# Second PSUM bank for the last part of the attention output, with the tail of the softmax-sum, value and projection steps reordered

A Trainium2 kernel in raw Bass, reviewed for correctness before it was run.

## The reference

~~~python
import numpy as np
import jax
import jax.numpy as jnp
def _softmax(x, axis=-1):
    return jax.nn.softmax(x, axis=axis)
def _gelu(x):
    return jax.nn.gelu(x, approximate=True)
def _silu(x):
    return jax.nn.silu(x)
def _sigmoid(x):
    return jax.nn.sigmoid(x)
def _layernorm(x, axis=-1, eps=1e-05):
    m = jnp.mean(x, axis=axis, keepdims=True)
    v = jnp.var(x, axis=axis, keepdims=True)
    return (x - m) / jnp.sqrt(v + eps)
def _scatter_add(tgt, idx, src, axis=0):
    return tgt.at[idx].add(src)
def _segment_sum(src, seg, n):
    return jax.ops.segment_sum(src, seg, n)
kernel_name = 'mk_perceiver_d1_seqx_r4_c975f2'
def setup_inputs(seed: int=0):
    np.random.seed(seed)
    _w = jnp.asarray
    def _rec_inputs():
        import jax
        import jax.numpy as jnp
        _rk = jax.random.key(seed)
        x = -0.0003929 + 0.9999 * jax.random.normal(jax.random.fold_in(_rk, 1), (1, 256, 256), jnp.float32)
        _lenS = 256 - jax.random.randint(jax.random.fold_in(_rk, 7), (1,), 0, max(1, 256 // 4) + 1, jnp.int32)
        _lenS2 = 4096 - jax.random.randint(jax.random.fold_in(_rk, 8), (1,), 0, max(1, 4096 // 4) + 1, jnp.int32)
        _ctx_1024P = jax.random.normal(jax.random.fold_in(_rk, 11), (1, 16, 256), jnp.float32)
        _ctx_1024c = jax.random.dirichlet(jax.random.fold_in(_rk, 511), 0.3 * jnp.ones((16,), jnp.float32), (1, 4096))
        _ctx_1024t = jnp.einsum('bsk,bkd->bsd', _ctx_1024c, _ctx_1024P)
        _ctx_1024t = _ctx_1024t * jax.lax.rsqrt(jnp.mean(jnp.square(_ctx_1024t)) + 1e-12) * 0.953939
        ctx_1024 = 2.81802e-05 + 1.00001 * (_ctx_1024t + 0.3 * jax.random.normal(jax.random.fold_in(_rk, 611), (1, 4096, 256), jnp.float32))
        return (x, ctx_1024)
    x, ctx_1024 = _rec_inputs()
    def _L0_xattn_setup():
        import jax, jax.numpy as jnp
        import numpy as np
        B, SQ, SV, D = (8, 512, 512, 256)
        key = jax.random.key(seed)
        kq, kv = jax.random.split(key)
        query = jax.random.normal(kq, (B, SQ, D), dtype=jnp.float32)
        value = jax.random.normal(kv, (B, SV, D), dtype=jnp.float32)
        return {'query': query, 'value': value}
    _L0_xattn_all = _L0_xattn_setup()
    _L0_xattn_in = {k: v for k, v in _L0_xattn_all.items() if k in ()}
    del _L0_xattn_all
    def _L0_attn_setup():
        import math
        import jax, jax.numpy as jnp
        import numpy as np
        N_EMBD = 256
        N_HEAD = 16
        HEAD_DIM = N_EMBD // N_HEAD
        def alibi_slopes(n_heads):
            start = 2.0 ** (-2.0 ** (-(math.log2(n_heads) - 3)))
            return np.array([start * start ** i for i in range(n_heads)], dtype=np.float32)
        key = jax.random.key(seed)
        k1, k2, k3 = jax.random.split(key, 3)
        B, T, C = (2, 512, N_EMBD)
        x = jax.random.normal(k1, (B, T, C), dtype=jnp.float32)
        w_attn = jax.random.normal(k2, (3 * C, C), dtype=jnp.float32) * (1.0 / math.sqrt(C))
        w_proj = jax.random.normal(k3, (C, C), dtype=jnp.float32) * (1.0 / math.sqrt(C))
        return {'x': x, 'w_attn': w_attn, 'w_proj': w_proj}
    _L0_attn_all = _L0_attn_setup()
    _L0_attn_in = {k: v for k, v in _L0_attn_all.items() if k in ('w_attn', 'w_proj')}
    del _L0_attn_all
    def _L0_ffn_setup():
        import jax, jax.numpy as jnp
        import numpy as np
        B, T, C, H, E = (4, 512, 256, 512, 8)
        CAPACITY_FACTOR = 1.0
        key = jax.random.key(seed)
        ks = jax.random.split(key, 5)
        scale = 0.02
        return {'x': jax.random.normal(ks[0], (B, T, C), dtype=jnp.float32), 'Wg': jax.random.normal(ks[1], (E, C), dtype=jnp.float32) * scale, 'W1': jax.random.normal(ks[2], (E, H, C), dtype=jnp.float32) * scale, 'W2': jax.random.normal(ks[3], (E, C, H), dtype=jnp.float32) * scale, 'W3': jax.random.normal(ks[4], (E, H, C), dtype=jnp.float32) * scale}
    _L0_ffn_all = _L0_ffn_setup()
    _L0_ffn_in = {k: v for k, v in _L0_ffn_all.items() if k in ('Wg', 'W1', 'W2', 'W3')}
    del _L0_ffn_all
    return {'x': x, 'ctx_1024': ctx_1024, 'L0_attn_w_attn': _L0_attn_in['w_attn'], 'L0_attn_w_proj': _L0_attn_in['w_proj'], 'L0_ffn_Wg': _L0_ffn_in['Wg'], 'L0_ffn_W1': _L0_ffn_in['W1'], 'L0_ffn_W2': _L0_ffn_in['W2'], 'L0_ffn_W3': _L0_ffn_in['W3']}
def reference(x, ctx_1024, L0_attn_w_attn, L0_attn_w_proj, L0_ffn_Wg, L0_ffn_W1, L0_ffn_W2, L0_ffn_W3):
    import jax
    import jax.numpy as jnp
    def _L0_xattn_ref(query, value):
        import jax, jax.numpy as jnp
        import numpy as np
        B, SQ, SV, D = (8, 512, 512, 256)
        scores = jnp.einsum('bqd,bkd->bqk', query, value)
        distribution = jax.nn.softmax(scores, axis=-1)
        attention = jnp.einsum('bqk,bkd->bqd', distribution, value)
        return attention
    def _L0_attn_ref(x, w_attn, w_proj):
        import math
        import jax, jax.numpy as jnp
        import numpy as np
        N_EMBD = 256
        N_HEAD = 16
        HEAD_DIM = N_EMBD // N_HEAD
        def alibi_slopes(n_heads):
            start = 2.0 ** (-2.0 ** (-(math.log2(n_heads) - 3)))
            return np.array([start * start ** i for i in range(n_heads)], dtype=np.float32)
        B, T, C = x.shape
        H, D = (N_HEAD, HEAD_DIM)
        qkv = x @ w_attn.T
        q, k, v = jnp.split(qkv, 3, axis=-1)
        q = q.reshape(B, T, H, D).transpose(0, 2, 1, 3)
        k = k.reshape(B, T, H, D).transpose(0, 2, 1, 3)
        v = v.reshape(B, T, H, D).transpose(0, 2, 1, 3)
        att = jnp.einsum('bhqd,bhkd->bhqk', q, k) * (1.0 / math.sqrt(D))
        pos = jnp.arange(T)
        rel = pos[None, :] - pos[:, None]
        slopes = jnp.asarray(alibi_slopes(H))[:, None, None]
        causal = rel <= 0
        bias = jnp.where(causal, slopes * rel, -jnp.inf)
        att = att + bias[None]
        att = jax.nn.softmax(att, axis=-1)
        y = jnp.einsum('bhqk,bhkd->bhqd', att, v)
        y = y.transpose(0, 2, 1, 3).reshape(B, T, C)
        return y @ w_proj.T
    def _L0_ffn_ref(x, Wg, W1, W2, W3):
        import jax, jax.numpy as jnp
        import numpy as np
        B, T, C, H, E = (4, 512, 256, 512, 8)
        CAPACITY_FACTOR = 1.0
        b, t, c = x.shape
        e = Wg.shape[0]
        n = b * t
        capacity = max(1, int(CAPACITY_FACTOR * n / e))
        x_flat = x.reshape(n, c)
        scores = (x_flat @ Wg.T).T
        top_vals, token_idx = jax.lax.top_k(scores, capacity)
        token_w = jax.nn.softmax(top_vals, axis=-1)
        xg = x_flat[token_idx]
        h = jax.nn.silu(jnp.einsum('eic,ehc->eih', xg, W1)) * jnp.einsum('eic,ehc->eih', xg, W3)
        y = jnp.einsum('eih,ech->eic', h, W2) * token_w[..., None]
        out = jnp.zeros_like(x_flat).at[token_idx.reshape(-1)].add(y.reshape(-1, c))
        return out.reshape(b, t, c)
    x = x + _L0_xattn_ref(_layernorm(x, axis=-1), ctx_1024)
    x = x + _L0_attn_ref(_layernorm(x, axis=-1), L0_attn_w_attn, L0_attn_w_proj)
    x = x + _L0_ffn_ref(_layernorm(x, axis=-1), L0_ffn_Wg, L0_ffn_W1, L0_ffn_W2, L0_ffn_W3)
    return x
_drawn_inputs = setup_inputs
def setup_inputs(seed=0):
    import zlib
    import numpy as np
    out = dict(_drawn_inputs(seed))
    spreads = {}
    factors = {'L0_ffn_Wg': 8.0, 'L0_ffn_W1': 8.0, 'L0_ffn_W2': 8.0, 'L0_ffn_W3': 8.0}
    for name, (base, spread) in spreads.items():
        noise = np.random.default_rng([zlib.crc32(name.encode()), seed]).standard_normal(out[name].shape)
        drawn = base * np.exp(spread * noise) if base else spread * noise
        out[name] = jnp.asarray(drawn.astype(out[name].dtype))
    for name, factor in factors.items():
        out[name] = (out[name] * factor).astype(out[name].dtype)
    return out
~~~

## The kernel before

This version passed the check below.

Parts that the change does not touch are left out, as marked.

~~~python
from contextlib import ExitStack
import concourse.bass as bass
import concourse.mybir as mybir
FP32 = mybir.dt.float32
FP32R = mybir.dt.float32r
ALU = mybir.AluOpType
ACT = mybir.ActivationFunctionType
AX = mybir.AxisListType
P = 128
T, C, S = 256, 256, 4096
TB, KC = T // P, C // P
CH = 512
NCH = S // CH
L = NCH - 1
NT = CH // P
NH, HD = 16, 16
NG = NH // 4
HPT = P // HD
E, H, CAP = 8, 512, 32
KH = H // P
EG = E // 4
EPS = 1e-5
MASKED = -1e30
TAKEN = -3e38
SLOPES = [2.0 ** (-0.5 * (h + 1)) for h in range(NH)]
# ... lines 26 to 29 left out
NU = 3 * NG
def parts(p):
    return (p, 0, TB) if p < NG - 1 else (NG - 1, p - NG + 1, p - NG + 2)
def build(nc, x, ctx_t, ctx_v, w_qkv, w_proj, w_gate, w_up, w_down, out):
    es = ExitStack()
    with es:
        def sb(name, shape, dtype=FP32):
            return es.enter_context(nc.sbuf_tensor(name, shape, dtype))
# ... lines 38 to 41 left out
        def sem(name):
            return es.enter_context(nc.semaphore(name))
        x_sb = sb("x_sb", [P, TB, C])
        v_sb = sb("v_sb", [P, NCH, NT, C])
        wqkv_sb = sb("wqkv_sb", [P, KC, 3 * C])
        wproj_sb = sb("wproj_sb", [P, NG, C])
        wg_sb = sb("wg_sb", [P, KC, E])
        wup_sb = sb("wup_sb", [P, E, 2, KC, H])
# ... lines 50 to 64 left out
        shrink = sb("shrink", [P, TB, NCH])
        rowsum = sb("rowsum", [P, TB, NCH])
        denom = sb("denom", [P, TB])
        rdenom = sb("rdenom", [P, TB])
        acc = sb("acc", [P, TB, C])
        q_hi = sb("q_hi", [P, KC, T], FP32R)
        q_lo = sb("q_lo", [P, KC, T], FP32R)
        k_hi = sb("k_hi", [P, 2, KC, CH], FP32R)
        k_lo = sb("k_lo", [P, 2, KC, CH], FP32R)
        v_hi = sb("v_hi", [P, 2, NT, C], FP32R)
        v_lo = sb("v_lo", [P, 2, NT, C], FP32R)
        p_hi = sb("p_hi", [P, TB, NT, P], FP32R)
        p_lo = sb("p_lo", [P, TB, NT, P], FP32R)
        before_up = [wup_sb[:, 4:8].rearrange("p e w k h -> p (e w k h)"), 0]
        before_dn = [wdn_sb[:, 4:8].rearrange("p e k c -> p (e k c)"), 0]
        over_v = [v_sb[:, :, :, :].rearrange("p i n c -> p (i n c)"), 0]
        bias = carve(before_up, NH * 3 * P, "p (h k) -> p h k", h=NH)
        probs = before_up[0][:, before_up[1]:before_up[1] + TB * CH].rearrange("p (b k) -> p b k", b=TB)
        biased = carve(before_up, 3 * 512, "p (s k) -> p s k", s=3)
        aprobsT = carve(before_dn, 2 * 4 * 3 * P, "p (s h m q) -> p s h m q", s=2, h=4, m=3)
        y_T = carve(before_dn, NG * T, "p (g t) -> p g t", g=NG)
        kM = carve(over_v, NH * T, "p (h k) -> p h k", h=NH)
        k_plain = carve(over_v, 2 * T, "p (m t) -> p m t", m=2)
        vpad = carve(over_v, TB * NH * 32, "p (k h d) -> p k h d", k=TB, h=NH)
        aprobs = carve(over_v, 3 * 512, "p (s k) -> p s k", s=3)
        q_T = carve(over_v, 2 * T, "p (m t) -> p m t", m=2)
        nmax = sb("nmax", [P, NU, 4])
        asum = sb("asum", [P, NG, TB, 4])
        rsum = sb("rsum", [P, TB, 4])
        rwide = sb("rwide", [P, TB, 4, 32])
        r_T = sb("r_T", [P, T])
        rel = sb("rel", [P, 3 * P])
        scores = sb("scores", [E, T])
        work = sb("work", [E, T])
        top = sb("top", [E, CAP])
        negtop = sb("negtop", [E, 1])
        expd = sb("expd", [E, T])
        taken = sb("taken", [E, T])
        place = sb("place", [E, 2, T])
        wsum = sb("wsum", [E, 1])
        pw = sb("pw", [P, TB * E])
        over_v[1] = 0
        xn_hi, xn_lo = (q[:, :, :].rearrange("p k t -> p (k t)").rearrange("p (b c) -> p b c", b=TB)
                        for q in (q_hi, q_lo))
        onehot = p_hi[:, 0].rearrange("p n q -> p (n q)").rearrange("p (b n) -> p b n", b=TB)
        weighted = carve(over_v, TB * E * CAP, "p (b n) -> p b n", b=TB)
        scatter = carve(over_v, EG * TB * P, "p (g b t) -> p g b t", g=EG, b=TB)
        xg_T = carve(over_v, KC * E * CAP, "p (k n) -> p k n", k=KC)
        act = carve(over_v, EG * H, "p (g h) -> p g h", g=EG)
        h_T = carve(over_v, EG * KH * P, "p (g k n) -> p g k n", g=EG, k=KH)
        y_e = carve(over_v, EG * C, "p (g c) -> p g c", g=EG)
        x_out = carve(over_v, TB * C, "p (b c) -> p b c", b=TB)
        banks = [es.enter_context(nc.psum_tensor(f"bank{i}", [P, 512], FP32)) for i in range(8)]
        s_bank, t_bank, o_bank = banks[0:2], banks[4:6], banks[6:8]
        ln_ps = [banks[2 + b][:, 0:C].rearrange("p (k t) -> p k t", k=KC) for b in range(TB)]
        k_ps, q_ps = ([banks[i][:, 0:C].rearrange("p (m t) -> p m t", m=2) for i in pair] for pair in ((1, 6), (0, 5)))
        v_ps = [banks[i][:, 0:C] for i in (4, 7)]
        as_bank = [banks[0], banks[1], banks[6]]
        at_bank = [banks[7], banks[2]]
        y_ps = banks[4][:, 0:T]
        r_ps = banks[4][:, T:2 * T]
        proj_ps = [banks[3][:, 0:C], banks[5][:, 0:C]]
        router_ps = banks[0][0:E, 0:T]
        place_ps = [banks[1][:, 0:TB * E], banks[4][:, 0:TB * E]]
        xg_ps = [banks[3][:, 0:E * CAP], banks[2][:, 0:E * CAP]]
        scatter_ps = banks[0][:, :].rearrange("p (g b t) -> p g b t", g=EG, b=TB)
        up_ps = [[banks[4], banks[5]], [banks[6], banks[7]]]
        hT_ps = [banks[1], banks[0]]
        down_ps = [banks[2][:, 0:C], banks[3][:, 0:C]]
        moe_ps = [banks[4][:, 0:C], banks[5][:, 0:C]]
        x_loaded = sem("x_loaded")
        first_kT_loaded = sem("first_kT_loaded")
        first_v_loaded = sem("first_v_loaded")
        kT_loaded = sem("kT_loaded")
        v_loaded = sem("v_loaded")
        wqkv_loaded = sem("wqkv_loaded")
        wproj_loaded = sem("wproj_loaded")
        wg_loaded = sem("wg_loaded")
        wup_loaded = [sem(f"wup_loaded{g}") for g in range(EG)]
        wdn_loaded = [sem(f"wdn_loaded{g}") for g in range(EG)]
        out_stored = sem("out_stored")
        const_step = sem("const_step")
        ident_ready = sem("ident_ready")
        power_ready = sem("power_ready")
        consts_ready = sem("consts_ready")
        dve_step = sem("dve_step")
        vareps_ready = sem("vareps_ready")
        rstd_ready = sem("rstd_ready")
        xn_ready = sem("xn_ready")
        xnT_in_psum = sem("xnT_in_psum")
        xnT_ready = sem("xnT_ready")
        scores_ready = sem("scores_ready")
        chunkmax_ready = sem("chunkmax_ready")
        negmax_ready = sem("negmax_ready")
        probs_ready = sem("probs_ready")
        shrink_ready = sem("shrink_ready")
        probsT_in_psum = sem("probsT_in_psum")
        q_hi_ready = sem("q_hi_ready")
        q_lo_ready = sem("q_lo_ready")
        k_hi_ready = sem("k_hi_ready")
        first_k_lo_ready = sem("first_k_lo_ready")
        k_lo_ready = sem("k_lo_ready")
        v_hi_ready = sem("v_hi_ready")
        v_lo_ready = sem("v_lo_ready")
        p_hi_ready = sem("p_hi_ready")
        p_lo_ready = sem("p_lo_ready")
        chunk_out_ready = sem("chunk_out_ready")
        denom_ready = sem("denom_ready")
        acc_ready = sem("acc_ready")
        qkv_in_psum = sem("qkv_in_psum")
        q_ready = sem("q_ready")
        k_plain_ready = sem("k_plain_ready")
        vpad_ready = sem("vpad_ready")
        rel_step = sem("rel_step")
        rel_ready = sem("rel_ready")
        vzero_ready = sem("vzero_ready")
        kM_ready = [sem(f"kM_ready{g}") for g in range(NG)]
        rwide_ready = sem("rwide_ready")
        ascores_ready = sem("ascores_ready")
        biased_ready = sem("biased_ready")
# ... lines 185 to 188 left out
        y_in_psum = sem("y_in_psum")
        y_T_ready = sem("y_T_ready")
        proj_ready = sem("proj_ready")
        router_in_psum = sem("router_in_psum")
# ... lines 193 to 220 left out
        def _(sync):
# ... lines 222 to 236 left out
            sync.dma_start(wdn_sb[:, 0:4], w_down[:, 0:4]).then_inc(wdn_loaded[0], 16)
            sync.wait_ge(aprobs_ready, NU)
            sync.dma_start(wup_sb[:, 4:8], w_up[:, 4:8]).then_inc(wup_loaded[1], 16)
            sync.wait_ge(proj_ready, TB)
# ... lines 241 to 246 left out
        def _(pool):
# ... lines 248 to 297 left out
            pool.wait_ge(v_lo_ready, NCH)
            nc.gpsimd.memset(vpad[:, :, :, HD:2 * HD], 0.0).then_inc(vzero_ready, 1)
            for b in range(TB):
                rstd_of(1, b)
            pool.wait_ge(k_plain_ready, TB)
            pool.wait_ge(consts_ready, 3)
            for g in (1, 3):
                for h in range(4 * g, 4 * g + 4):
                    nc.gpsimd.tensor_scalar(kM[:, h], k_plain[:, h // HPT], headmask[:, h % HPT:h % HPT + 1], None,
                                            ALU.mult).then_inc(kM_ready[g], 1)
            for b in range(TB):
                rstd_of(2, b)
# ... lines 310 to 313 left out
            nc.gpsimd.tensor_tensor(weighted[:, :, :].rearrange("p b (e j) -> p (b e) j", j=CAP),
                                    onehot.rearrange("p b (e j) -> p (b e) j", j=CAP).bitcast(FP32),
                                    pw[:, :].unsqueeze(2).to_broadcast([P, TB * E, CAP]),
                                    ALU.mult).then_inc(weighted_ready, 1)
        @block.vector
        def _(dve):
            steps = [0]
            def step(ins):
                steps[0] += 1
                ins.then_inc(dve_step, 1)
                dve.wait_ge(dve_step, steps[0])
            def norm_stats(b):
                step(nc.vector.bn_stats(stats[:, b], x_sb[:, b]))
                step(nc.vector.bn_aggr(meanvar[:, b], stats[:, b]))
                nc.vector.tensor_scalar(vareps[:, b:b + 1], meanvar[:, b, 1:2], EPS, None,
                                        ALU.add).then_inc(vareps_ready, 1)
            def norm_apply(n, b):
                dve.wait_ge(rstd_ready, TB * n + b + 1)
                nc.vector.tensor_scalar(xn[:, b], x_sb[:, b], meanvar[:, b, 0:1], rstd[:, b:b + 1], ALU.subtract,
                                        ALU.mult).then_inc(xn_ready, 1)
            dve.wait_ge(x_loaded, 16)
            for b in range(TB):
# ... lines 336 to 339 left out
            for k, ready in ((0, first_k_lo_ready), (1, k_lo_ready)):
# ... lines 341 to 343 left out
                dve.wait_ge(q_hi_ready, b + 1)
                cols = slice(b * P, (b + 1) * P)
                nc.vector.tensor_tensor(q_lo[:, :, cols], ln_ps[b], q_hi[:, :, cols].bitcast(FP32),
                                        ALU.subtract).then_inc(q_lo_ready, 1)
            def bias_heads(first, end):
                for h in range(first, end):
                    nc.vector.tensor_scalar(bias[:, h], rel[:, :], SLOPES[h], None, ALU.mult)
            dve.wait_ge(rel_ready, 2)
            bias_heads(0, NB0)
# ... lines 353 to 373 left out
            def next_out(i, b, turn=None, before=None):
# ... lines 375 to 379 left out
                nc.vector.scalar_tensor_tensor(denom[:, b:b + 1], denom[:, b:b + 1], shrink[:, b, bass.ds(i, 1)],
                                               rowsum[:, b, bass.ds(i, 1)], ALU.mult,
                                               ALU.add).then_inc(denom_ready, 1)
                dve.wait_ge(chunk_out_ready, turn + 1)
                dve.wait_ge(acc_ready, before + 1)
                nc.vector.scalar_tensor_tensor(acc[:, b], acc[:, b], shrink[:, b, bass.ds(i, 1)],
                                               o_bank[b][:, 0:C], ALU.mult, ALU.add).then_inc(acc_ready, 1)
            for b in range(TB):
                first_max(b)
# ... lines 389 to 408 left out
            next_max(L, 0)
            lo_of(L - 1, 1)
            next_out(L - 1, 0)
            def add_attention(b, turn):
                dve.wait_ge(denom_ready, turn + 1)
                step(nc.vector.reciprocal(rdenom[:, b:b + 1], denom[:, b:b + 1]))
                dve.wait_ge(acc_ready, turn + 1)
                step(nc.vector.scalar_tensor_tensor(x_sb[:, b], acc[:, b], rdenom[:, b:b + 1], x_sb[:, b], ALU.mult,
                                                    ALU.add))
            lo_of(L, 0)
            next_max(L, 1)
            next_out(L - 1, 1)
            lo_of(L, 1)
            next_out(L, 0)
            add_attention(0, 2 * L)
            norm_stats(0)
            next_out(L, 1)
            norm_apply(1, 0)
            add_attention(1, 2 * L + 1)
            norm_stats(1)
            norm_apply(1, 1)
            bias_heads(NB0, NH)
            dve.wait_ge(k_plain_ready, TB)
            dve.wait_ge(consts_ready, 3)
            def mask_k(g):
                for h in range(4 * g, 4 * g + 4):
                    nc.vector.tensor_scalar(kM[:, h], k_plain[:, h // HPT], headmask[:, h % HPT:h % HPT + 1], None,
                                            ALU.mult).then_inc(kM_ready[g], 1)
            def bias_unit(n):
                g, b, heads, keys = units(n)
                dve.wait_ge(ascores_ready, n + 1)
                if n >= 3:
                    dve.wait_ge(aprobs_ready, n - 2)
                for m, j in enumerate(heads):
                    at = (1 - b) * 2 * P
                    last = nc.vector.tensor_tensor_reduce(
                        out=biased[:, n % 3, m * keys:(m + 1) * keys], in0=as_bank[n % 3][:, m * keys:(m + 1) * keys],
                        in1=bias[:, 4 * g + j, at:at + keys], scale=-1.0, scalar=-MASKED, op0=ALU.add, op1=ALU.min,
                        accum_out=nmax[:, n, m:m + 1])
                last.then_inc(biased_ready, 1)
            def copy_q0(g):
                n = 3 * g
                dve.wait_ge(aprobsT_in_psum, n + 1)
                if g >= 2:
                    dve.wait_ge(y_in_psum, g - 1)
                nc.vector.tensor_copy(aprobsT[:, g % 2, :, 0], at_bank[n % 2][:, :].rearrange(
                    "p (h q) -> p h q", h=4)).then_inc(aprobsT_q0_ready, 1)
            def spread_sums(p):
                g, b0, b1 = parts(p)
                dve.wait_ge(aprobs_ready, 3 * g + (3 if b1 == TB else 1))
                step(nc.vector.reciprocal(rsum[:, b0:b1], asum[:, g, b0:b1]))
                if 0 < p < NG:
                    dve.wait_ge(y_in_psum, p)
                nc.vector.tensor_copy(rwide[:, b0:b1], rsum[:, b0:b1].unsqueeze(3).to_broadcast(
                    [P, b1 - b0, 4, 32])).then_inc(rwide_ready, 1)
            def normalize_y(p):
                g, b0, b1 = parts(p)
                cols = slice(b0 * P, b1 * P)
                dve.wait_ge(y_in_psum, p + 1)
                step(nc.vector.tensor_copy(r_T[:, cols], r_ps[:, cols]))
                nc.vector.tensor_tensor(y_T[:, g, cols], y_ps[:, cols], r_T[:, cols], ALU.mult).then_inc(y_T_ready, 1)
                if p < NG - 1:
                    dve.wait_ge(y_T_ready, p + 1)
            def add_projected(b):
                dve.wait_ge(proj_ready, b + 1)
                step(nc.vector.tensor_tensor(x_sb[:, b], proj_ps[b], x_sb[:, b], ALU.add))
                norm_stats(b)
            mask_k(0)
            for n in range(NU):
                bias_unit(n)
                if n == 1:
                    mask_k(2)
                if n % 3 == 2:
                    copy_q0(n // 3)
                if n >= 3 and n % 3 == 0:
                    spread_sums(n // 3 - 1)
                if n >= 5 and n % 3 == 2:
                    normalize_y(n // 3 - 1)
            spread_sums(NG - 1)
            spread_sums(NG)
            normalize_y(NG - 1)
            add_projected(0)
            normalize_y(NG)
            norm_apply(2, 0)
            add_projected(1)
            norm_apply(2, 1)
            dve.wait_ge(router_in_psum, 1)
            for r in range(CAP // 8):
                best = top[:, 8 * r:8 * r + 8]
                left = router_ps if r == 0 else work[:, :]
                step(nc.vector.max(best, left))
                if r == 0:
                    nc.vector.tensor_scalar(negtop[:, :], top[:, 0:1], -1.0, None, ALU.mult)
                step(nc.vector.match_replace(out=work[:, :], in_to_replace=best, in_values=left, imm_value=TAKEN))
                if r == 0:
                    nc.vector.tensor_copy(scores[:, :], router_ps).then_inc(scores_kept, 1)
            step(nc.vector.tensor_scalar(taken[:, :], work[:, :], TAKEN / 2, None, ALU.is_le))
            step(nc.vector.tensor_tensor_scan(place[:, 0], ones_row[:, :], taken[:, :], 0.0, ALU.mult, ALU.add))
            nc.vector.tensor_tensor(place[:, 0], place[:, 0], taken[:, :], ALU.mult).then_inc(place_ready, 1)
            dve.wait_ge(expd_ready, 1)
            nc.vector.tensor_tensor_reduce(out=expd[:, :], in0=expd[:, :], in1=taken[:, :], scale=1.0, scalar=0.0,
                                           op0=ALU.mult, op1=ALU.add, accum_out=wsum[:, :]).then_inc(wsum_ready, 1)
            dve.wait_ge(place_in_psum, 1)
            for b in range(TB):
                nc.vector.tensor_tensor(onehot[:, b].rearrange("p (e j) -> p e j", j=CAP),
                                        place_ps[0][:, b * E:(b + 1) * E].unsqueeze(2).to_broadcast([P, E, CAP]),
                                        slot_no[:, :].unsqueeze(1).to_broadcast([P, E, CAP]),
                                        ALU.is_equal).then_inc(onehot_ready, 1)
            dve.wait_ge(wsum_ready, 1)
            step(nc.vector.reciprocal(wsum[:, :], wsum[:, :]))
            nc.vector.tensor_scalar(place[:, 1], expd[:, :], wsum[:, :], None, ALU.mult).then_inc(weight_ready, 1)
            dve.wait_ge(place_in_psum, 2)
            nc.vector.tensor_copy(pw[:, :], place_ps[1]).then_inc(pw_ready, 1)
            dve.wait_ge(xg_in_psum, 2)
            nc.vector.tensor_copy(xg_T[:, 1], xg_ps[1]).then_inc(xg1_ready, 1)
            for g in range(EG):
                dve.wait_ge(silu_ready, g + 1)
                dve.wait_ge(up_in_psum, g + 1)
                nc.vector.tensor_tensor(act[:, g], up_ps[g][1][:, :], act[:, g], ALU.mult).then_inc(act_ready, 1)
            for g in range(EG):
                dve.wait_ge(down_in_psum, g + 1)
                nc.vector.tensor_copy(y_e[:, g], down_ps[g]).then_inc(y_e_ready, 1)
            for b in range(TB):
                dve.wait_ge(moe_in_psum, b + 1)
                nc.vector.tensor_tensor(x_out[:, b], moe_ps[b], x_sb[:, b], ALU.add).then_inc(x_final, 1)
        @block.scalar
        def _(act_eng):
            act_e = act_eng
            def norm_T(n, b):
                act_e.wait_ge(xnT_in_psum, TB * n + b + 1)
                nc.scalar.activation(xnT[:, :, b * P:(b + 1) * P], ln_ps[b], ACT.Copy).then_inc(xnT_ready, 1)
            def split_k(i, first=False):
                act_e.wait_ge(first_kT_loaded if first else kT_loaded, 16 if first else i * 16)
                nc.scalar.activation(k_hi[:, i % 2], kT[:, i], ACT.Copy).then_inc(k_hi_ready, 1)
            def split_v(i, first=False):
                act_e.wait_ge(first_v_loaded if first else v_loaded, 16 if first else i * 16)
                nc.scalar.activation(v_hi[:, i % 2], v_sb[:, i], ACT.Copy).then_inc(v_hi_ready, 1)
            split_k(0, True)
# ... lines 547 to 596 left out
            for b in range(TB):
                cols = slice(b * P, (b + 1) * P)
                act_e.wait_ge(qkv_in_psum, 3 * b + 1)
                nc.scalar.activation(k_plain[:, :, cols], k_ps[b], ACT.Copy).then_inc(k_plain_ready, 1)
                if b == 0:
                    norm_T(1, 1)
                act_e.wait_ge(qkv_in_psum, 3 * b + 2)
                nc.scalar.activation(q_T[:, :, cols], q_ps[b], ACT.Copy, scale=HD ** -0.5).then_inc(q_ready, 1)
                act_e.wait_ge(qkv_in_psum, 3 * b + 3)
                nc.scalar.activation(vpad[:, b, :, 0:HD], v_ps[b].rearrange("p (h d) -> p h d", h=NH),
                                     ACT.Copy).then_inc(vpad_ready, 1)
            def exp_unit(n):
# ... lines 609 to 618 left out
            def copy_q1(n):
# ... lines 620 to 623 left out
                nc.scalar.activation(aprobsT[:, g % 2, heads[0]:heads[0] + 2, 1:3],
                                     at_bank[n % 2][:, :].rearrange("p (h m q) -> p h m q", h=2, m=2),
                                     ACT.Copy).then_inc(aprobsT_q1_ready, 1)
            for n in range(NU + 1):
                if n < NU:
                    exp_unit(n)
                if n >= 1 and (n - 1) % 3:
                    copy_q1(n - 1)
            for b in range(TB):
# ... lines 633 to 651 left out
            copy_hidden(1)
        @block.tensor
        def _(pe):
            def norm_T(n, b):
                pe.wait_ge(xn_ready, TB * n + b + 1)
                for k in range(KC):
                    last = nc.tensor.transpose(ln_ps[b][:, k], xn[:, b, k * P:(k + 1) * P], ident[:, :])
                last.then_inc(xnT_in_psum, 1)
            def keep_warm(bank, times):
                for _ in range(times):
                    nc.tensor.matmul(bank[:, 0:P], ident[:, :], ident[:, :], start=True, stop=True)
            pe.wait_ge(ident_ready, 1)
            keep_warm(banks[7], W0)
            norm_T(0, 0)
            norm_T(0, 1)
            keep_warm(banks[7], W1)
            def scores_of(i, b, halves=False):
                pe.wait_ge(first_k_lo_ready if halves else k_lo_ready, 1 if halves else i + 1)
                cols = slice(b * P, (b + 1) * P)
                for k in range(KC):
                    if halves and k:
                        pe.wait_ge(k_lo_ready, 1)
                    nc.tensor.matmul(s_bank[b][:, :], q_hi[:, k, cols], k_hi[:, i % 2, k], start=(k == 0), stop=False)
                    nc.tensor.matmul(s_bank[b][:, :], q_hi[:, k, cols], k_lo[:, i % 2, k], start=False, stop=False)
                    last = nc.tensor.matmul(s_bank[b][:, :], q_lo[:, k, cols], k_hi[:, i % 2, k], start=False,
                                            stop=(k == KC - 1))
                last.then_inc(scores_ready, 1)
            def transpose_of(i, b, first=False):
# ... lines 680 to 682 left out
                for n in range(NT):
                    last = nc.tensor.transpose(t_bank[b][:, n * P:(n + 1) * P], probs[:, b, n * P:(n + 1) * P],
                                               ident[:, :])
                last.then_inc(probsT_in_psum, 1)
            def values_of(i, b, first=False, before=None):
# ... lines 688 to 691 left out
                for n in range(NT):
                    nc.tensor.matmul(o_bank[b][:, 0:C], p_hi[:, b, n], v_hi[:, i % 2, n], start=(n == 0), stop=False)
                    nc.tensor.matmul(o_bank[b][:, 0:C], p_hi[:, b, n], v_lo[:, i % 2, n], start=False, stop=False)
                    last = nc.tensor.matmul(o_bank[b][:, 0:C], p_lo[:, b, n], v_hi[:, i % 2, n], start=False,
                                            stop=(n == NT - 1))
                last.then_inc(chunk_out_ready, 1)
# ... lines 698 to 721 left out
            transpose_of(L - 1, 1)
            values_of(L - 1, 0)
            transpose_of(L, 0)
            scores_of(L, 1)
            values_of(L - 1, 1)
            transpose_of(L, 1)
            values_of(L, 0)
            keep_warm(banks[0], W4)
            values_of(L, 1)
            keep_warm(banks[0], W2)
            norm_T(1, 0)
            pe.wait_ge(wqkv_loaded, 16)
            pe.wait_ge(p_lo_ready, TB * NCH)
            for b in range(TB):
                pe.wait_ge(xnT_ready, b + 1)
                cols = slice(b * P, (b + 1) * P)
                for which, ps in ((1, k_ps), (0, q_ps)):
                    for m in range(2):
                        for k in range(KC):
                            at = which * C + m * P
                            last = nc.tensor.matmul(ps[b][:, m], wqkv_sb[:, k, at:at + P], xnT[:, k, cols],
                                                    start=(k == 0), stop=(k == KC - 1))
                    last.then_inc(qkv_in_psum, 1)
                    if b == 0 and not which:
                        norm_T(1, 1)
                for k in range(KC):
                    last = nc.tensor.matmul(v_ps[b], xnT[:, k, cols], wqkv_sb[:, k, 2 * C:3 * C],
                                            start=(k == 0), stop=(k == KC - 1))
                last.then_inc(qkv_in_psum, 1)
            def scores_unit(n):
                g, b, heads, keys = units(n)
                if n == 0:
                    pe.wait_ge(q_ready, TB)
                if n % 3 == 0:
                    pe.wait_ge(kM_ready[g], 4)
                if n >= 3:
                    pe.wait_ge(biased_ready, n - 2)
                h = 4 * g + heads[0]
                nc.tensor.matmul(as_bank[n % 3][:, :], q_T[:, h // HPT, b * P:(b + 1) * P],
                                 kM[:, h:h + len(heads), 0:keys], start=True, stop=True).then_inc(ascores_ready, 1)
            def transpose_unit(n):
                pe.wait_ge(aprobs_ready, n + 1)
                if n == 0:
                    pe.wait_ge(vpad_ready, TB)
                if n >= 2:
                    if (n - 2) % 3 == 0:
                        pe.wait_ge(aprobsT_q0_ready, (n - 2) // 3 + 1)
                    else:
                        pe.wait_ge(aprobsT_q1_ready, 2 * ((n - 2) // 3) + (n - 2) % 3)
                for m in range(4):
                    last = nc.tensor.transpose(at_bank[n % 2][:, m * P:(m + 1) * P],
                                               aprobs[:, n % 3, m * P:(m + 1) * P], ident[:, :])
                last.then_inc(aprobsT_in_psum, 1)
            def values_part(p):
                g, b0, b1 = parts(p)
                if b0 == 0:
                    pe.wait_ge(aprobsT_q0_ready, g + 1)
                if b1 == TB:
                    pe.wait_ge(aprobsT_q1_ready, 2 * g + 2)
                if p:
                    pe.wait_ge(y_T_ready, p)
                pe.wait_ge(rwide_ready, p + 1)
                for b in range(b0, b1):
                    nc.tensor.transpose(r_ps[:, b * P:(b + 1) * P], rwide[:, b].rearrange("p j d -> p (j d)"),
                                        ident[:, :])
                for j in range(4):
                    last = nc.tensor.matmul(y_ps[32 * j:32 * j + 32, b0 * P:b1 * P], vpad[:, 0, 4 * g + j],
                                            aprobsT[:, g % 2, j, b0:b1].rearrange("p m q -> p (m q)"), start=True,
                                            stop=(b1 < TB))
                if b1 == TB:
                    for j in range(4):
                        last = nc.tensor.matmul(y_ps[32 * j:32 * j + 32, P:2 * P], vpad[:, 1, 4 * g + j],
                                                aprobsT[:, g % 2, j, 2], start=False, stop=True)
                last.then_inc(y_in_psum, 1)
            def project(p):
                g, b0, b1 = parts(p)
                pe.wait_ge(y_T_ready, p + 1)
                if p == 0:
                    pe.wait_ge(wproj_loaded, 16)
                for b in range(b0, b1):
                    last = nc.tensor.matmul(proj_ps[b], y_T[:, g, b * P:(b + 1) * P], wproj_sb[:, g],
                                            start=(g == 0), stop=(g == NG - 1))
                    if g == NG - 1:
                        last.then_inc(proj_ready, 1)
            for n in range(3):
                scores_unit(n)
            for n in range(NU):
                if 3 <= n + 2 < NU:
                    scores_unit(n + 2)
                transpose_unit(n)
                if n >= 3 and n % 3 == 0:
                    values_part(n // 3 - 1)
                if n >= 5 and n % 3 == 2:
                    project(n // 3 - 1)
            values_part(NG - 1)
            project(NG - 1)
            values_part(NG)
            project(NG)
            for b in range(TB):
                norm_T(2, b)
            pe.wait_ge(wg_loaded, 16)
            for b in range(TB):
                pe.wait_ge(xnT_ready, TB + b + 1)
                cols = slice(b * P, (b + 1) * P)
                for k in range(KC):
                    last = nc.tensor.matmul(router_ps[:, cols], wg_sb[:, k], xnT[:, k, cols], start=(k == 0),
                                            stop=(k == KC - 1))
            last.then_inc(router_in_psum, 1)
            def place_T(a):
                for b in range(TB):
                    last = nc.tensor.transpose(place_ps[a][:, b * E:(b + 1) * E], place[:, a, b * P:(b + 1) * P],
                                               ident[0:E, 0:E])
                last.then_inc(place_in_psum, 1)
            keep_warm(banks[6], W3)
            pe.wait_ge(place_ready, 1)
            place_T(0)
            pe.wait_ge(xn_lo_ready, 1)
            for b in range(TB):
                pe.wait_ge(onehot_ready, b + 1)
                for k in range(KC):
                    for part in (xn_hi, xn_lo):
                        last = nc.tensor.matmul(xg_ps[k], part[:, b, k * P:(k + 1) * P], onehot[:, b],
                                                start=(b == 0 and part is xn_hi),
                                                stop=(b == TB - 1 and part is xn_lo))
                    if b == TB - 1:
                        last.then_inc(xg_in_psum, 1)
            pe.wait_ge(weight_ready, 1)
            place_T(1)
            pe.wait_ge(xg0_ready, 1)
            pe.wait_ge(xg1_ready, 1)
            pe.wait_ge(pw_ready, 1)
            def up(g, w, ready):
                for k in range(KC):
                    for j in range(4):
                        e = 4 * g + j
                        last = nc.tensor.matmul(up_ps[g][w][32 * j:32 * j + 32, :], xg_T[:, k, e * CAP:(e + 1) * CAP],
                                                wup_sb[:, e, w, k], start=(k == 0), stop=(k == KC - 1))
                last.then_inc(ready, 1)
            def hidden_T(g):
                pe.wait_ge(act_ready, g + 1)
                for k in range(KH):
                    last = nc.tensor.transpose(hT_ps[g][:, k * P:(k + 1) * P], act[:, g, k * P:(k + 1) * P],
                                               ident[:, :])
                last.then_inc(hT_in_psum, 1)
            def down(g):
                pe.wait_ge(hT_ready, g + 1)
                for k in range(KH):
                    for j in range(4):
                        last = nc.tensor.matmul(down_ps[g][32 * j:32 * j + 32, :], h_T[:, g, k, 32 * j:32 * j + 32],
                                                wdn_sb[:, 4 * g + j, k], start=(k == 0), stop=(k == KH - 1))
                last.then_inc(down_in_psum, 1)
            def back_to_tokens(g):
                pe.wait_ge(y_e_ready, g + 1)
                for b in range(TB):
                    last = nc.tensor.matmul(moe_ps[b], scatter[:, g, b], y_e[:, g], start=(g == 0),
                                            stop=(g == EG - 1))
                    if g == EG - 1:
# ... lines 879 to 885 left out
            for g in range(EG):
                for b in range(TB):
                    last = nc.tensor.transpose(scatter_ps[:, g, b], weighted[:, b, g * P:(g + 1) * P], ident[:, :])
            last.then_inc(scatter_in_psum, 1)
            hidden_T(0)
# ... lines 891 to 899 left out
def kernel(x, ctx_1024, L0_attn_w_attn, L0_attn_w_proj, L0_ffn_Wg, L0_ffn_W1, L0_ffn_W2, L0_ffn_W3):
# ... lines 901 to 906 left out
    w_proj = np.asarray(L0_attn_w_proj)
    padded = np.zeros((P, NG, C), w_proj.dtype)
    padded.reshape(4, 32, NG, C)[:, 0:HD] = w_proj.T.reshape(NG, 4, HD, C).transpose(1, 2, 0, 3)
    up = [np.asarray(w).transpose(2, 0, 1).reshape(KC, P, E, H).transpose(1, 2, 0, 3)
          for w in (L0_ffn_W1, L0_ffn_W3)]
# ... lines 912 to 923 left out
    aps = [nc.dram_tensor(k, a.shape, mybir.dt.from_np(a.dtype), kind="ExternalInput").ap()
           for k, a in arrays.items()]
    aps.append(nc.dram_tensor("x_out_dram", (P, TB, C), FP32, kind="ExternalOutput").ap())
# ... lines 927 to 930 left out
~~~

## The change

The last attention group is handled in two parts, and both used PSUM bank 4, so the second part's matmuls had to wait until the Vector engine had normalised the first. The change gives part 4 its own accumulator in bank 0, which the attention scores no longer need by then, and drops that wait. It also issues `spread_sums(NG - 1)` earlier on the Vector engine and moves `project(NG - 2)` behind `values_part(NG - 1)`. The tensor engine can then run the last value matmuls while normalisation proceeds.

~~~diff
--- before.py
+++ after.py
@@ -120,10 +120,9 @@
         k_ps, q_ps = ([banks[i][:, 0:C].rearrange("p (m t) -> p m t", m=2) for i in pair] for pair in ((1, 6), (0, 5)))
         v_ps = [banks[i][:, 0:C] for i in (4, 7)]
         as_bank = [banks[0], banks[1], banks[6]]
         at_bank = [banks[7], banks[2]]
-        y_ps = banks[4][:, 0:T]
-        r_ps = banks[4][:, T:2 * T]
+        y_ps, r_ps = ([bank[:, at:at + T] for bank in [banks[4]] * NG + [banks[0]]] for at in (0, T))
         proj_ps = [banks[3][:, 0:C], banks[5][:, 0:C]]
         router_ps = banks[0][0:E, 0:T]
         place_ps = [banks[1][:, 0:TB * E], banks[4][:, 0:TB * E]]
         xg_ps = [banks[3][:, 0:E * CAP], banks[2][:, 0:E * CAP]]
@@ -464,10 +463,10 @@
             def normalize_y(p):
                 g, b0, b1 = parts(p)
                 cols = slice(b0 * P, b1 * P)
                 dve.wait_ge(y_in_psum, p + 1)
-                step(nc.vector.tensor_copy(r_T[:, cols], r_ps[:, cols]))
-                nc.vector.tensor_tensor(y_T[:, g, cols], y_ps[:, cols], r_T[:, cols], ALU.mult).then_inc(y_T_ready, 1)
+                step(nc.vector.tensor_copy(r_T[:, cols], r_ps[p][:, cols]))
+                nc.vector.tensor_tensor(y_T[:, g, cols], y_ps[p][:, cols], r_T[:, cols], ALU.mult).then_inc(y_T_ready, 1)
                 if p < NG - 1:
                     dve.wait_ge(y_T_ready, p + 1)
             def add_projected(b):
                 dve.wait_ge(proj_ready, b + 1)
@@ -481,11 +480,12 @@
                 if n % 3 == 2:
                     copy_q0(n // 3)
                 if n >= 3 and n % 3 == 0:
                     spread_sums(n // 3 - 1)
+                if n == NU - 1:
+                    spread_sums(NG - 1)
                 if n >= 5 and n % 3 == 2:
                     normalize_y(n // 3 - 1)
-            spread_sums(NG - 1)
             spread_sums(NG)
             normalize_y(NG - 1)
             add_projected(0)
             normalize_y(NG)
@@ -777,21 +777,21 @@
                 if b0 == 0:
                     pe.wait_ge(aprobsT_q0_ready, g + 1)
                 if b1 == TB:
                     pe.wait_ge(aprobsT_q1_ready, 2 * g + 2)
-                if p:
+                if 0 < p < NG:
                     pe.wait_ge(y_T_ready, p)
                 pe.wait_ge(rwide_ready, p + 1)
                 for b in range(b0, b1):
-                    nc.tensor.transpose(r_ps[:, b * P:(b + 1) * P], rwide[:, b].rearrange("p j d -> p (j d)"),
+                    nc.tensor.transpose(r_ps[p][:, b * P:(b + 1) * P], rwide[:, b].rearrange("p j d -> p (j d)"),
                                         ident[:, :])
                 for j in range(4):
-                    last = nc.tensor.matmul(y_ps[32 * j:32 * j + 32, b0 * P:b1 * P], vpad[:, 0, 4 * g + j],
+                    last = nc.tensor.matmul(y_ps[p][32 * j:32 * j + 32, b0 * P:b1 * P], vpad[:, 0, 4 * g + j],
                                             aprobsT[:, g % 2, j, b0:b1].rearrange("p m q -> p (m q)"), start=True,
                                             stop=(b1 < TB))
                 if b1 == TB:
                     for j in range(4):
-                        last = nc.tensor.matmul(y_ps[32 * j:32 * j + 32, P:2 * P], vpad[:, 1, 4 * g + j],
+                        last = nc.tensor.matmul(y_ps[p][32 * j:32 * j + 32, P:2 * P], vpad[:, 1, 4 * g + j],
                                                 aprobsT[:, g % 2, j, 2], start=False, stop=True)
                 last.then_inc(y_in_psum, 1)
             def project(p):
                 g, b0, b1 = parts(p)
@@ -810,13 +810,14 @@
                     scores_unit(n + 2)
                 transpose_unit(n)
                 if n >= 3 and n % 3 == 0:
                     values_part(n // 3 - 1)
-                if n >= 5 and n % 3 == 2:
+                if n >= 5 and n % 3 == 2 and n < NU - 1:
                     project(n // 3 - 1)
             values_part(NG - 1)
+            project(NG - 2)
+            values_part(NG)
             project(NG - 1)
-            values_part(NG)
             project(NG)
             for b in range(TB):
                 norm_T(2, b)
             pe.wait_ge(wg_loaded, 16)
~~~

## The check

The check is the build for the chip, then a run in the instruction-level simulator with its race detector on. The run must end, and the outputs must be finite and agree with the reference within bounds. The ways it can end:

A. it passes
B. a data race: two accesses to the same memory (SBUF, PSUM or DRAM) that nothing orders, a PSUM bank conflict among them
C. a semaphore race: a wait that different increments can meet, or an increment or clear that is not ordered with a wait and can change what the wait sees
D. deadlock or hang: instructions wait on each other for ever, whether the build finds the cycle, the simulator stops, or the run times out
E. NaN or inf turns up in an output or on the way
F. wrong values: finite, but they differ from the reference by more than the check allows
G. a read of memory that was never written or still holds another tile's data, or an access out of bounds
H. the build refuses the kernel: no space, an operand or instruction that the hardware rules do not allow, or a check of the builder such as low-precision accumulation
I. the chip stops the program with an error

## The review, before the run

With NG = 4, NU = 12 and TB = 2, `parts` gives p = 0..2 as whole groups, p = 3 as (3,0,1) and p = 4 as (3,1,2). The new lists have five entries: bank 4 for p = 0..3 and bank 0 for p = 4. All indices are in range.

**Bank 0 reuse: safe.**
- Its last earlier tenant is score unit 9 (`as_bank[0]`), read by `bias_unit(9)`.
- `values_part(4)` waits for `rwide_ready` 5. That comes from `spread_sums(4)`, later in the Vector stream and behind `aprobs_ready` 12.
- The next tenant is `router_ps`. It follows `project(4)`, which waits for `y_T_ready` 5, so `normalize_y(4)` has finished reading.

**Bank 4: safe.** `values_part(3)` still waits for `y_T_ready` 3. Part 4 no longer touches the bank, so dropping its wait exposes nothing. `normalize_y(3)` reads bank 4 while PE writes bank 0.

**Accumulation: safe.**
- In bank 0 the transpose to `r_ps[4]` comes first. The `start=True` matmuls then clear bits, not data, and each second matmul adds on its own quadrant and columns.
- `project` still runs g = 0, 1, 2, 3 for each b.

**Deadlock: none found.**
- The Vector engine at n = 11 runs `bias_unit(11)`, `copy_q0(3)`, `spread_sums(3)`, `normalize_y(2)`. The middle two need `y_in_psum` 2 and 3, which `values_part(1)` and `values_part(2)` give at PE trips 6 and 9.
- `transpose_unit(11)` needs `aprobsT_q0_ready` 4, which `copy_q0(3)` gives.
- `values_part(3)` needs `rwide_ready` 4 and `y_T_ready` 3; `values_part(4)` needs `rwide_ready` 5. None of these needs a later PE step.
- Totals stay at 5 for `rwide_ready`, `y_in_psum` and `y_T_ready`, and 2 for `proj_ready`.

**`r_T`, `rwide` and `asum`: safe.**
- `normalize_y(3)` and `normalize_y(4)` use disjoint columns of `r_T`. The earlier read by part 2 is fenced by `dve.wait_ge(y_T_ready, p + 1)`.
- `rwide` is rewritten only after `y_in_psum` 3.
- `asum[:, 3, 0]` is complete at `aprobs_ready` 10.

**`rsum`: the doubtful place.**
- `spread_sums(2)` at n = 9 ends with a `tensor_copy` that reads `rsum[:, 0:2]` and raises `rwide_ready` to 3.
- The next writer is `step(nc.vector.reciprocal(rsum[:, b0:b1], asum[:, g, b0:b1]))` in `spread_sums(3)`, on `rsum[:, 0:1]`.
- Before the change `normalize_y(2)` stood between them. Its wait for `y_in_psum` 3 implies `values_part(2)`, which waits for `rwide_ready` 3, so the read was ordered.
- Now `spread_sums(3)` runs ahead of `normalize_y(2)`. Its own wait for `y_in_psum` 3 comes after the reciprocal and protects only `rwide`.

The Vector waits between the copy and the reciprocal do not close this:
- `ascores_ready` 11 and 12 come from PE work ahead of `values_part(2)`.
- `aprobs_ready` 8, 9 and 10 depend at most on `biased_ready` 10, raised by `bias_unit(9)` before the copy was issued.
- `aprobsT_in_psum` 10 comes from `transpose_unit(9)`, just before `values_part(2)` in the PE stream.
- `y_in_psum` 2 is one part too early.
- No `step` wait falls between the two; the next one follows the reciprocal itself.

The read and the overwrite are therefore ordered only by both being Vector instructions. The Trainium skill's VectorE page says an unsynchronised same-engine read-after-write is unsafe, and the kernel uses `step` for such pairs. Its guard after the last reader of `r_T`, skipped only where columns are disjoint, suggests that write-after-read pairs are fenced too.

Several Vector instructions lie between, so the values should come out right. The open question is whether the detector accepts in-order issue for a write after a read. If it does, the kernel passes. `rsum` deserves the least trust.

**Numerics, shapes and dtypes:** unchanged.

Chances: A 0.40, B 0.52, C 0.02, D 0.02, E 0.01, F 0.01, G 0.01, H 0.01, I 0.00.

Forecast: B.

## The result

The version failed with a data race.

~~~text
RaceCondition: Single-core race (core 0)
WRITE(rsum) without proper synchronization with prior op READ(rsum) which is DVE instruction #195, but this WRITE is only synchronized with DVE instructions through #194.
Prior Instruction I-545 : DVE TensorCopy wait:S[y_in_psum]>=2 out=[dt.float32@rwide_set:[[256, 128], [1, 256]]] in=[dt.float32@rsum_set:[[8, 128], [1, 8], [0, 32]]]  update:S[rwide_ready]++1
Current Instruction I-558 : DVE Reciprocal wait:S[aprobs_ready]>=10 out=[dt.float32@rsum_set:[[8, 128], [1, 4]]] in=[dt.float32@asum_set+24:[[32, 128], [1, 4]]]  update:S[dve_step]++1
~~~

## The repair

A later version passed the same check. Against the failing version:

~~~diff
--- before.py
+++ after.py
@@ -84,19 +84,19 @@
         aprobsT = carve(before_dn, 2 * 4 * 3 * P, "p (s h m q) -> p s h m q", s=2, h=4, m=3)
         y_T = carve(before_dn, NG * T, "p (g t) -> p g t", g=NG)
         kM = carve(over_v, NH * T, "p (h k) -> p h k", h=NH)
         k_plain = carve(over_v, 2 * T, "p (m t) -> p m t", m=2)
         vpad = carve(over_v, TB * NH * 32, "p (k h d) -> p k h d", k=TB, h=NH)
         aprobs = carve(over_v, 3 * 512, "p (s k) -> p s k", s=3)
         q_T = carve(over_v, 2 * T, "p (m t) -> p m t", m=2)
         nmax = sb("nmax", [P, NU, 4])
         asum = sb("asum", [P, NG, TB, 4])
-        rsum = sb("rsum", [P, TB, 4])
+        rsum = sb("rsum", [P, 2, TB, 4])
         rwide = sb("rwide", [P, TB, 4, 32])
         r_T = sb("r_T", [P, T])
         rel = sb("rel", [P, 3 * P])
         scores = sb("scores", [E, T])
         work = sb("work", [E, T])
         top = sb("top", [E, CAP])
         negtop = sb("negtop", [E, 1])
         expd = sb("expd", [E, T])
         taken = sb("taken", [E, T])
@@ -449,22 +449,22 @@
                 n = 3 * g
                 dve.wait_ge(aprobsT_in_psum, n + 1)
                 if g >= 2:
                     dve.wait_ge(y_in_psum, g - 1)
                 nc.vector.tensor_copy(aprobsT[:, g % 2, :, 0], at_bank[n % 2][:, :].rearrange(
                     "p (h q) -> p h q", h=4)).then_inc(aprobsT_q0_ready, 1)
             def spread_sums(p):
                 g, b0, b1 = parts(p)
                 dve.wait_ge(aprobs_ready, 3 * g + (3 if b1 == TB else 1))
-                step(nc.vector.reciprocal(rsum[:, b0:b1], asum[:, g, b0:b1]))
+                step(nc.vector.reciprocal(rsum[:, g % 2, b0:b1], asum[:, g, b0:b1]))
                 if 0 < p < NG:
                     dve.wait_ge(y_in_psum, p)
-                nc.vector.tensor_copy(rwide[:, b0:b1], rsum[:, b0:b1].unsqueeze(3).to_broadcast(
+                nc.vector.tensor_copy(rwide[:, b0:b1], rsum[:, g % 2, b0:b1].unsqueeze(3).to_broadcast(
                     [P, b1 - b0, 4, 32])).then_inc(rwide_ready, 1)
             def normalize_y(p):
                 g, b0, b1 = parts(p)
                 cols = slice(b0 * P, b1 * P)
                 dve.wait_ge(y_in_psum, p + 1)
                 step(nc.vector.tensor_copy(r_T[:, cols], r_ps[p][:, cols]))
                 nc.vector.tensor_tensor(y_T[:, g, cols], y_ps[p][:, cols], r_T[:, cols], ALU.mult).then_inc(y_T_ready, 1)
                 if p < NG - 1:
                     dve.wait_ge(y_T_ready, p + 1)
~~~

## Which parts matter

Each of these was run through the same check:

- only the part of the repair at lines 93 to 93 (from `rsum = sb("rsum", [P, TB, 4])`) of the failing version: was refused by the build ("AssertionError: reciprocal free size mismatch: AP[0] has 16 elements per partition, AP[1] has 8 elements per partition /   line 928, in kernel: build(nc, *aps) /   line 317, in build: @block.vector")
- only the part of the repair at lines 458 to 461 (from `step(nc.vector.reciprocal(rsum[:, b0:b1], asum[:, g, b0:b1]))`) of the failing version: was refused by the build ("AssertionError: reciprocal free size mismatch: AP[0] has 2 elements per partition, AP[1] has 8 elements per partition /   line 928, in kernel: build(nc, *aps) /   line 317, in build: @block.vector")

## Why

The diff moves `spread_sums(NG - 1)` into the loop, under `if n == NU - 1:`, so that it runs ahead of `normalize_y(2)`. With NG = 4 and NU = 12 this is `spread_sums(3)` at n = 11.

The two instructions in the message can be counted out.
- The write is `step(nc.vector.reciprocal(rsum[:, b0:b1], asum[:, g, b0:b1]))` of `spread_sums(3)`. Its input is `asum_set+24`, which is `asum[:, 3, 0]` (3 groups of 8 elements), and its wait is `aprobs_ready` >= 10, which is 3 * 3 + 1.
- The read is the `tensor_copy` into `rwide` of `spread_sums(2)` at n = 9. It waits for `y_in_psum` >= 2, which is p = 2.

The read covers all 8 elements of `rsum`, and the write covers the first 4.

The `step` on the reciprocal of `spread_sums(2)` makes the Vector engine wait for that reciprocal. The `tensor_copy` after it has only `.then_inc(rwide_ready, 1)`. This fits "DVE instruction #195" as the copy and "through #194" as the reciprocal just before it.

After the copy, the Vector stream runs `bias_unit(10)`, `bias_unit(11)`, `copy_q0(3)` and then `spread_sums(3)`. The waits passed before the new reciprocal are these:
- `ascores_ready` 11 and 12,
- `aprobs_ready` 8, 9 and 10,
- `aprobsT_in_psum` 10,
- `y_in_psum` 2.

None of them needs `rwide_ready` 3, and no `step` falls in between.

In the passing version `normalize_y(2)` came first. It waits for `y_in_psum` 3, which is raised by `values_part(2)`, and that part had itself waited for `rwide_ready` 3. So a wait meant for PSUM also ordered the read of `rsum` before the next write. In the failing version `spread_sums(3)` reaches its own `y_in_psum` 3 only after the reciprocal, where it protects `rwide` alone.

The repair gives `rsum` two slots, `rsum = sb("rsum", [P, 2, TB, 4])`, and indexes both the reciprocal and the copy with `g % 2`. Part 2 now uses slot 0, and parts 3 and 4 use slot 1 on different columns.

The last reader of slot 1 before part 3 is the copy of `spread_sums(1)`, which raises `rwide_ready` to 2. `values_part(1)` waits for that and then raises `y_in_psum` to 2. The Vector engine waits for this value in `spread_sums(2)`, before the reciprocal of part 3. Slot 0 is handed from part 0 to part 2 in the same way, through `y_in_psum` 1. The repair therefore removes the conflict and does not merely quiet the check.

The partial runs show that the declaration and the two indexed uses belong together. The declaration alone gives 16 elements against 8, and the indexing alone gives 2 against 8; the build refuses both. They do not test any other cure.

The second bank for `y_ps` and `r_ps`, the dropped wait for part 4 and the new order of `project` have nothing to do with this fault. The repair leaves them as they are and passes.

Two other cures follow from the same reasoning, both not run. One is a wait for `rwide_ready` 3 before the reciprocal of `spread_sums(3)`. The other is to put `spread_sums(NG - 1)` back behind `normalize_y(2)`.

## On a chip

Probably only the checker objects: both accesses are Vector instructions, the reader is issued first, and at least three other Vector instructions (two bias units and `copy_q0(3)`) lie between it and the overwrite. This rests on the code and on the Trainium skill's VectorE page, which measures stale data for a same-engine read after a write with nothing in between and finds one intervening instruction enough to remove it. It gives no measurement for a write after a read, and nothing was run on a chip.

## The review in hindsight

The review named the fault and chose the right letter. The deciding step was to ask what the moved call had been standing behind: "Before the change `normalize_y(2)` stood between them." It then listed every Vector wait between the copy and the reciprocal and found none that implies `rwide_ready` 3. It also saw that the later `y_in_psum` 3 wait "protects only `rwide`".

It left 0.40 on a pass because it was unsure whether the detector accepts issue order for a write after a read. The fence `dve.wait_ge(y_T_ready, p + 1)` after the last reader of `r_T`, which the review cited, only suggests that it does not.

At least one statement went further than the printed code. That `aprobs_ready` 10 depends at most on `biased_ready` 10 rests on `exp_unit`, whose body is left out. The message agrees with it as far as the copy is concerned, since the write was synchronised only through the instruction before the copy.

## What to carry to other kernels

When a call is moved ahead of another on the same engine, list the waits it used to stand behind and ask which buffers they ordered by the way. A wait on a matmul result can also prove that an earlier copy had finished reading a small scratch buffer. In this check, issue order on the Vector engine does not order a write after a read. Where a second slot is used as the cure, check that the previous reader of each slot is still ordered before its next writer.
